# A change to a kernel

A Trainium2 kernel in raw Bass. Each change is traced through the code before it is run; then its result is given, and at the end why.

## The inputs

From the reference program:

~~~python
kernel_name = 'mk_adj_ffn_d2_adj_r2_054f98'
~~~

The reference program's inputs, by name, type and shape:

~~~text
x: float32 [64, 128, 128]
adj: int32 [64, 128, 128]
L0_gnn_W: float32 [128, 128]
L0_gnn_a: float32 [256]
L0_ffn_router_w1: float32 [128, 64]
L0_ffn_router_b1: float32 [64]
L0_ffn_router_w2: float32 [64, 6]
L0_ffn_router_b2: float32 [6]
L0_ffn_expert_w1: float32 [6, 128, 128]
L0_ffn_expert_b1: float32 [6, 128]
L0_ffn_expert_w2: float32 [6, 128, 128]
L0_ffn_expert_b2: float32 [6, 128]
L0_ffn_expert_w3: float32 [6, 128, 128]
L0_ffn_expert_b3: float32 [6, 128]
L1_gnn_W: float32 [128, 128]
L1_gnn_a: float32 [256, 1]
L1_ffn_Wr: float32 [128, 8]
L1_ffn_br: float32 [8]
L1_ffn_W1: float32 [8, 128, 256]
L1_ffn_b1: float32 [8, 256]
L1_ffn_W2: float32 [8, 256, 128]
L1_ffn_b2: float32 [8, 128]
L1_ffn_gamma: float32 [128]
L1_ffn_beta: float32 [128]
~~~

## The kernel

This version passes the check below. Parts that the changes do not touch are left out, as marked.

~~~python
import concourse.bass as bass
from concourse import mybir
F32 = mybir.dt.float32
F32R = mybir.dt.float32r
BF16 = mybir.dt.bfloat16
I32 = mybir.dt.int32
U32 = mybir.dt.uint32
ALU = mybir.AluOpType
ACT = mybir.ActivationFunctionType
AX = mybir.AxisListType.X
P = 128
NG = 64
GG = 4
N = NG // GG
GW = GG * P
E0 = 6
RH = 64
E1 = 8
# ... lines 19 to 25 left out
CAPACITY = float(-(-NG * P * 5 // (4 * E1)))
# ... lines 27 to 37 left out
def settle(eng, sem, value=1):
# ... lines 39 to 41 left out
def tiles(ap):
    return ap.rearrange("p (t d) -> p t d", t=GG)
# ... lines 44 to 71 left out
def norm_root(st, p, eps, minus_half, g, rstd_used):
    p.wait_ge(st["var_ready"], g + 1)
    p.tensor_tensor(st["vare"][:, :], st["mv"][:, :, 1], eps[:, :], ALU.add).then_inc(st["vare_ready"], 1)
# ... lines 75 to 77 left out
def norm_shift(st, p, minus_one, g):
    p.wait_ge(st["rstd_ready"], g + 1)
    p.tensor_tensor(st["shift0"][:, :], st["mv"][:, :, 0], st["rstd"][:, :], ALU.mult).then_inc(st["shift_step"], 1)
# ... lines 81 to 99 left out
    def sem(what):
        return nc.alloc_semaphore(name + "_" + what)
# ... lines 102 to 111 left out
    st["src"] = sb("src", P, BF16)
# ... lines 113 to 158 left out
def attn_pe_rows(st, pe, identb, g):
    pe.wait_ge(st["split_step"], 4 * g + 4)
    pe.transpose(st["bank"].bitcast(BF16)[:, 0:P], st["src"][:, :], identb[:, :]).then_inc(st["rows_done"], 1)
# ... lines 162 to 206 left out
def attn_act_elu(st, a, g):
    a.wait_ge(st["y_ready"], g + 1)
    a.activation(st["lk"][:, :], st["y"][:, :], ACT.Exp).then_inc(st["yexp_ready"], 1)
    a.wait_ge(st["yexp_ready"], g + 1)
    a.activation(st["lk"][:, :], st["lk"][:, :], ACT.Relu, bias=1.0, scale=-1.0).then_inc(st["yneg_ready"], 1)
# ... lines 212 to 219 left out
def attn_dve_max(st, v, g):
# ... lines 221 to 225 left out
    v.tensor_reduce(st["nm"][:, :], tiles(st["lk"][:, :]), AX, ALU.max, negate=True).then_inc(st["nm_ready"], 1)
def attn_dve_y(st, v, g):
    v.wait_ge(st["agg_done"], g + 1)
    v.reciprocal(st["rsum"][:, :], st["parts"][:, :, 0]).then_inc(st["rsum_ready"], 1)
# ... lines 230 to 236 left out
def attn_pool_split(st, p, zero, g):
    p.wait_ge(st["wh_ready"], g + 1)
    need(p, st["rows_done"], g)
    p.tensor_tensor(part_of(st, 0), scores_of(st), zero[:, :, :], ALU.add).then_inc(st["split_step"], 1)
    p.wait_ge(st["split_step"], 4 * g + 1)
    p.tensor_tensor(st["rest"][:, :, :], scores_of(st), part_of(st, 0), ALU.subtract).then_inc(st["split_step"], 1)
    p.wait_ge(st["split_step"], 4 * g + 2)
    p.tensor_tensor(part_of(st, 1), st["rest"][:, :, :], zero[:, :, :], ALU.add).then_inc(st["split_step"], 1)
    p.wait_ge(st["split_step"], 4 * g + 3)
    p.tensor_tensor(part_of(st, 2), st["rest"][:, :, :], part_of(st, 1), ALU.subtract).then_inc(st["split_step"], 1)
def attn_pool_residual(st, p, x, src, const_ready, g):
    settle(p, const_ready)
    p.wait_ge(st["elu_ready"], g + 1)
    p.tensor_tensor(x[:, cols(g)], src, st["prT"][:, :], ALU.add).then_inc(st["x_ready"], 1)
def build(nc, A, out):
    def sb(name, shape, dt=F32):
        return nc.alloc_sbuf_tensor(name, shape, dt)
    def sem(name):
        return nc.alloc_semaphore(name)
    bank = [nc.alloc_psum_tensor("bank%d" % b, [P, GW], F32)[:, :] for b in range(4)]
    wide = nc.alloc_psum_tensor("wide", [P, 4 * GW], F32)
    bank += [wide[:, b * GW:(b + 1) * GW] for b in range(4)]
    b_h2, b_h1, b_out, b_pool, b_at0, b_parts, b_at1, b_misc = bank
# ... lines 260 to 269 left out
    ident = sb("ident", [P, P])
    identb = sb("identb", [P, P], BF16)
    ones = sb("ones", [P, P])
    minus_half = sb("minus_half", [P, GG])
    minus_one = sb("minus_one", [P, GG])
    eps = sb("eps", [P, GG])
# ... lines 276 to 285 left out
    xnTh = sb("xnTh", [P, 2, GW], F32R)
# ... lines 287 to 292 left out
    w1h = sb("w1h", [P, E0 * P], F32R)
# ... lines 294 to 306 left out
    wide_w = sb("wide_w", [P, E0, GW])
    h1 = sb("h1", [P, 2, GW])
    h2 = sb("h2", [P, 2, GW])
    h2w = sb("h2w", [P, 2, GW])
# ... lines 311 to 324 left out
    W2 = sb("W2", [P, E1, FF])
    msum = sb("msum", [P, NG])
    wr = sb("wr", [P, E1])
    br = sb("br", [NG, E1])
    gamma = sb("gamma", [P, P])
    beta = sb("beta", [P, P])
    hd = sb("hd", [NG, 12, E1])
    top8 = sb("top8", [NG, 8])
    top8i = sb("top8i", [NG, 8], U32)
    pairs = sb("pairs", [NG, 4])
    diag = sb("diag", [NG, 4, NG])
# ... lines 336 to 338 left out
    b2e = sb("b2e", [E1, P])
    expert = sb("expert", [NG, E1])
    gates = sb("gates", [NG, 2, E1])
    gatesT = sb("gatesT", [E1, NG])
    bmix = sb("bmix", [NG, P])
    b1col = sb("b1col", [P, FC, E1])
    w1c = mask[:, :].bitcast(F32).rearrange("p (s k f) -> p s k f", s=SLOT, k=2)
    w_dram = nc.dram_tensor("w_scratch", (2, E0, GW), F32).ap()
    w1r = wide_w[:, 2:E0, :].rearrange("p a b -> p (a b)").rearrange("p (e f) -> p e f", e=E1)
# ... lines 348 to 354 left out
    fin = [at1["pr"], at1["prT"]]
# ... lines 356 to 398 left out
    xnT3_ready = sem("xnT3_ready")
    msum_done = sem("msum_done")
    msum_ready = sem("msum_ready")
    res_normed = sem("res_normed")
    head_pe = sem("head_pe")
# ... lines 404 to 409 stand in the diff
    bmix_stored = sem("bmix_stored")
    bmix_loaded = [sem("bmix_loaded%d" % q) for q in range(2)]
    w1_resident = sem("w1_resident")
    w1_loaded = [sem("w1_loaded%d" % q) for q in range(SLOT)]
# ... lines 414 to 420 left out
    fin_ready = sem("fin_ready")
    stored = [sem("stored%d" % q) for q in range(2)]
# ... lines 423 to 434 left out
    def chosen(engine, first, count):
        return nc.values_load_multi_w_load_instructions(
            gidx[0:1, bass.ds(first * 2, 2 * count)], engines=(engine,), min_val=0, max_val=E1 - 1,
# ... lines 438 to 447 left out
    with nc.Block() as block:
        @block.sync
        def _(sp):
            xg = A["x"].rearrange("(g t) p d -> g p t d", t=GG)
            ag = A["adj"].rearrange("(g t) p d -> g p t d", t=GG)
            def load_late():
# ... lines 454 to 456 left out
                with nc.allow_non_contiguous_dma(reason="bias columns, once"):
# ... lines 458 to 460 left out
                sp.dma_start(b2e[:, :], A["L1_ffn_b2"]).then_inc(late_loaded, 16)
# ... lines 462 to 465 left out
            def load(g, par):
                settle(sp, const_ready)
                need(sp, x_loaded, 16 * g)
                sp.dma_start(tiles(x[:, cols(g)]), xg[g] if isinstance(g, int) else
                             xg[bass.ds(g, 1)].rearrange("a p t d -> p (a t) d")).then_inc(x_loaded, 16)
                if par >= 0:
# ... lines 472 to 474 left out
                    sp.dma_start(tiles(xin[:, par, :]), xg[g] if isinstance(g, int) else
# ... lines 476 to 479 left out
                sp.dma_start(tiles(adj_in[:, max(par, 0), :]), ag[g] if isinstance(g, int) else
# ... lines 481 to 511 left out
            def load_w1(g, par, first=0, count=GG):
                picked = chosen(mybir.EngineType.SP, GG * g + first, count)
                for t in range(first, first + count):
                    slot = GG * par + t
                    need(sp, up_done, GG * g + t + 1 - SLOT)
                    for k in range(2):
                        sp.dma_start(w1c[:, slot, k, :], A["L1_ffn_W1"][bass.ds(picked[2 * (t - first) + k], 1)]
                                     .rearrange("a d f -> d (a f)")).then_inc(w1_loaded[slot], 16)
            def load_bmix(g, par):
                settle(sp, const_ready)
                need(sp, res_normed, g - 1)
                sp.dma_start(wide_w[:, par, :], bmix_dram[bass.ds(g * GG, GG), :].rearrange("g d -> (g d)")
# ... lines 524 to 535 stand in the diff
                load_bmix(g, 0)
                load_w1(g + 1, 1)
                load_bmix(g + 1, 1)
        @block.gpsimd
        def _(p):
            p.memset(b3[:, :], 0.0).then_inc(b3_zero, 1)
            p.memset(ident[:, :], 0.0).then_inc(const_step, 1)
# ... lines 543 to 545 left out
            for m in (ident, identb):
# ... lines 547 to 551 left out
            p.memset(eps[:, :], EPS).then_inc(const_ready, 1)
            p.memset(minus_one[:, :], -1.0).then_inc(const_ready, 1)
            p.memset(ones[:, :], 1.0).then_inc(const_ready, 1)
# ... lines 555 to 557 left out
            p.memset(at0["src"][:, :], 0.0).then_inc(spread_step, 1)
            p.memset(at1["src"][:, :], 0.0).then_inc(spread_step, 1)
# ... lines 560 to 576 left out
            def expert_numbers():
                for e in range(E1):
                    p.memset(expert[:, e:e + 1], float(e)).then_inc(bmix_step, 1)
            def body(i, i0):
                if live("attn0", i0):
                    attn_pool_split(at0, p, zero, i + 2)
                if i0 == 0:
                    norm_root(rn, p, eps, minus_half, 1, rn["xn_ready"])
                if live("attn1", i0):
                    norm_root(at1["norm"], p, eps, minus_half, i - 1, at1["wh_ready"])
# ... lines 587 to 592 left out
                if live("pool", i0):
                    g = i - 2
                    norm_root(pn, p, eps, minus_half, g, pn["xn_ready"])
                    norm_shift(pn, p, minus_one, g)
                    p.tensor_copy(rstd3[:, bass.ds(g * GG, GG)], pn["rstd"][:, :])
                if live("norm0", i0):
                    norm_root(at0["norm"], p, eps, minus_half, i + 3, at0["wh_ready"])
                if live("route", i0, 1) and i0 != -LEAD["route"]:
                    norm_root(rn, p, eps, minus_half, i + 2, rn["xn_ready"])
                if i0 == -LEAD["norm0"]:
                    later_constants()
                if i0 == 1 - LEAD["norm0"]:
# ... lines 605 to 610 stand in the diff
                if g0 > 0:
                    norm_root(fn, p, eps, minus_half, g - 1, fn["xn_ready"])
                    norm_shift(fn, p, minus_one, g - 1)
                need(p, fin_ready, g - 1)
                p.tensor_tensor(tiles(xb[par][:, :]), tiles(x[:, cols(g)]),
                                beta[:, :].unsqueeze(1).broadcast_to([P, GG, P]), ALU.add).then_inc(xb_ready, 1)
            def finish(g, par):
                p.wait_ge(fn["xn_ready"], g + 1)
                p.tensor_tensor(tiles(sm[par][:, :]), tiles(sm[par][:, :]),
                                gamma[:, :].unsqueeze(1).broadcast_to([P, GG, P]), ALU.mult)\
                    .then_inc(scaled_ready, 1)
            for g in range(4):
                group(g, g, g % 2)
# ... lines 624 to 631 stand in the diff
                a.dma_start(at0["a"][:, :], A["L0_gnn_a"].rearrange("(t p) -> p t", p=P)).then_inc(early_loaded, 16)
                a.dma_start(at1["a"][:, :], A["L1_gnn_a"].rearrange("(t p) a -> p (t a)", p=P))\
                    .then_inc(early_loaded, 16)
                a.dma_start(rb1[:, :], A["L0_ffn_router_b1"].unsqueeze(1)).then_inc(small_loaded, 16)
# ... lines 636 to 647 left out
            a.activation(at0["nm"][:, :], eps[:, :], ACT.Copy)
            def relu2(n, e):
                a.wait_ge(l2_done, n + 1)
                need(a, h2w_ready, n - 1)
                a.activation(h2[:, e % 2, :], b_h2[:, :], ACT.Relu, bias=b2[:, e:e + 1]).then_inc(h2_ready, 1)
            def relu1(n, e):
                a.wait_ge(l1_done, n + 1)
                a.activation(h1[:, e % 2, :], b_h1[:, :], ACT.Relu, bias=b1[:, e:e + 1]).then_inc(h1_ready, 1)
            def x_tile(g):
                return lambda t: x[:, bass.ds(g * GW + t * P, P)]
            def buf_tile(buf):
                return lambda t: buf[:, t * P:(t + 1) * P]
            def pooled(g):
                a.wait_ge(p_xnT_done, g + 1)
                for t in range(GG):
                    m = bass.ds(g * GG + t, 1)
                    last = a.activation(xnT3[:, bass.ds(g * GW + t * P, P)], b_pool[:, t * P:(t + 1) * P],
                                        ACT.Copy, accum_out=msum[:, m])
                last.then_inc(xnT3_ready, 1)
            def body(i, i0):
# ... lines 668 to 683 left out
                def route_high(g, par):
                    a.wait_ge(r_xnT_done, g + 1)
                    need(a, l1_done, (g - 1) * E0)
                    a.activation(xnTh[:, par, :], b_misc[:, :], ACT.Copy).then_inc(xnTh_ready, 1)
# ... lines 688 to 691 left out
                if last(i0):
                    for q in range(2):
                        h = slice(2 * q * P, 2 * (q + 1) * P)
                        a.wait_ge(at1["y_ready"], N + q)
                        a.activation(at1["lk"][:, h], at1["y"][:, h], ACT.Exp).then_inc(at1["yexp_ready"], 1)
                        a.wait_ge(at1["yexp_ready"], N + q)
                        a.activation(at1["lk"][:, h], at1["lk"][:, h], ACT.Relu, bias=1.0, scale=-1.0)\
# ... lines 699 to 703 left out
                def route_relu(g):
                    a.wait_ge(rh_done, g + 1)
                    need(a, lg_done, g)
                    a.activation(rh[0:RH, :], b_misc[0:RH, :], ACT.Relu, bias=rb1[:, :]).then_inc(rh_ready, 1)
# ... lines 708 to 723 left out
                if route:
                    a.wait_ge(route_step, ROUTE * (i + 1) + 2)
                    a.activation(pe0[:, :, :], lgd[:, :, :], ACT.Exp).then_inc(pe0_ready, 1)
# ... lines 727 to 734 left out
                if route:
                    a.wait_ge(route_step, ROUTE * (i + 1) + 5)
                    a.activation(pq[:, :, :], pd[:, :, :], ACT.Exp).then_inc(pq_ready, 1)
# ... lines 738 to 742 left out
                if i0 == -LEAD["route"]:
                    a.wait_ge(wrow_done, 1)
                    a.activation(wrow[:, :], b_misc[0:KB, 0:P], ACT.Copy).then_inc(wrow_ready, 1)
# ... lines 746 to 766 left out
            rounds(a, body)
            a.wait_ge(msum_done, 1)
            a.activation(msum[:, NG - GG:NG], b_pool[:, 0:GG], ACT.Copy).then_inc(msum_ready, 1)
            a.wait_ge(head_dve, 2)
# ... lines 771 to 781 stand in the diff
                for j in range(2 * FC):
                    k, c = j // FC, j % FC
                    s = slice(j * P, (j + 1) * P)
                    last = a.activation(hid[t][:, s], up_bank[t][:, s], ACT.Gelu,
                                        bias=b1col[:, c, bass.ds(experts[k], 1)])
                last.then_inc(gelu_ready, 1)
            outg = out.rearrange("(g t) p d -> g p t d", t=GG)
            def store(g, par):
                settle(a, const_ready)
                a.wait_ge(fin_ready, g + 1)
                dst = outg[g] if isinstance(g, int) else outg[bass.ds(g, 1)].rearrange("a p t d -> p (a t) d")
                a.dma_start(dst, tiles(fin[par][:, :])).then_inc(stored[par], 16)
            def group(g, g0, par):
                picked = chosen(mybir.EngineType.Activation, GG * g, GG)
                if g0 == 0:
                    a.wait_ge(w1_resident, 16)
                    for t in range(2):
# ... lines 799 to 804 stand in the diff
                        norm_apply_act(fn, a, buf_tile(sm[par]), buf_tile(sm[par]), g - 2)
                    if t == 2 and g0 > 2:
                        store(g - 3, 1 - par)
            a.wait_ge(gidx_ready, 1)
            for g in range(4):
                group(g, g, g % 2)
            with a.Fori(4, N - 1, 2) as g:
                group(g, 4, 0)
# ... lines 813 to 824 stand in the diff
        def _(v):
            for j, at in enumerate((at0, at1)):
                v.wait_ge(wT_done, j + 1)
                v.tensor_copy(at["wT"][:, :], at["bank"][:, 0:P]).then_inc(wT_ready, 1)
# ... lines 829 to 834 left out
            def split_w1():
# ... lines 836 to 838 left out
                v.tensor_copy(w1h[:, :], raw).then_inc(split_step, 1)
                v.tensor_copy(rw1h[:, :], h2[:, 0, 0:RH]).then_inc(split_step, 1)
                v.wait_ge(split_step, 3)
                v.tensor_tensor(w1l[:, :], raw, w1h[:, :].bitcast(F32), ALU.subtract).then_inc(split_step, 1)
                v.tensor_tensor(rw1l[:, :], h2[:, 0, 0:RH], rw1h[:, :].bitcast(F32), ALU.subtract)\
                    .then_inc(split_step, 1)
            def split_b3():
# ... lines 846 to 848 left out
                v.tensor_reduce(rowtile[:, :], tilemark[:, :, :], AX, ALU.max).then_inc(split_step, 1)
                v.tensor_copy(b3h[:, :], b3[:, :]).then_inc(split_step, 1)
                v.wait_ge(split_step, 7)
                v.tensor_tensor(b3l[:, :], b3[:, :], b3h[:, :].bitcast(F32), ALU.subtract).then_inc(split_step, 1)
                v.wait_ge(split_step, 8)
                for t in range(GG):
                    v.tensor_scalar(b3x[0:64, t, :], b3h[0:64, :].bitcast(F32), rowtile[0:64, t:t + 1], None, ALU.mult)
                    v.tensor_scalar(b3x[64:KB, t, :], b3l[64:KB, :], rowtile[64:KB, t:t + 1], None, ALU.mult)\
                        .then_inc(split_step, 1)
            def x_tile(g):
                return lambda t: x[:, bass.ds(g * GW + t * P, P)]
            def buf_tile(buf):
                return lambda t: buf[:, t * P:(t + 1) * P]
            def make_mask(g, par):
                v.wait_ge(adj_loaded, 16 * g + 16)
                v.tensor_scalar(mask[:, cols(g)], adj_in[:, par, :], 0.0, MASKED, ALU.is_le, ALU.mult)\
                    .then_inc(mask_ready, 1)
            def weigh(n, g, e):
# ... lines 867 to 869 left out
                v.tensor_tensor(h2w[:, e % 2, :], h2[:, e % 2, :], wide_w[:, e, :], ALU.mult).then_inc(h2w_ready, 1)
            def route_first(g):
                base = ROUTE * g
                v.wait_ge(lg_done, g + 1)
                lg = b_misc[:, 0:GG * E0].rearrange("p (t e) -> p t e", t=GG)
                v.tensor_reduce(lgmx[:, :], lg, AX, ALU.max).then_inc(route_step, 1)
                v.wait_ge(route_step, base + 1)
                v.tensor_tensor(lgd[:, :, :], lg, lgmx[:, :].unsqueeze(2).broadcast_to([P, GG, E0]),
                                ALU.subtract).then_inc(route_step, 1)
            def route_rank(g):
                base = ROUTE * g
                v.wait_ge(pe0_ready, g + 1)
                v.tensor_reduce(psum_[:, :], pe0[:, :, :], AX, ALU.add).then_inc(route_step, 1)
                v.wait_ge(route_step, base + 3)
                v.reciprocal(prc[:, :], psum_[:, :]).then_inc(route_step, 1)
                v.wait_ge(route_step, base + 4)
                v.scalar_tensor_tensor(pd[:, :, :], pe0[:, :, :], -1.0,
                                       prc[:, :].unsqueeze(2).broadcast_to([P, GG, E0]), ALU.add, ALU.mult)\
                    .then_inc(route_step, 1)
                v.scalar_tensor_tensor(lifted[:, :, :], pe0[:, :, :], LIFT,
                                       prc[:, :].unsqueeze(2).broadcast_to([P, GG, E0]), ALU.mult, ALU.mult)\
# ... lines 891 to 894 left out
                v.tensor_tensor(over[:, :, :, :], other, mine, ALU.subtract).then_inc(route_step, 1)
# ... lines 896 to 900 left out
                v.tensor_reduce(rank[:, :], over[:, :, :, :].rearrange("p t a b -> p (t a) b"), AX, ALU.add)\
                    .then_inc(route_step, 1)
            def route_weights(g):
# ... lines 904 to 906 left out
                v.scalar_tensor_tensor(pqs[:, :, :].rearrange("p t e -> p (t e)"), rank[:, :], 2.0,
                                       pq[:, :, :].rearrange("p t e -> p (t e)"), ALU.is_lt, ALU.mult)\
                    .then_inc(route_step, 1)
                v.wait_ge(route_step, base + 10)
                v.tensor_reduce(qsum[:, :], pqs[:, :, :], AX, ALU.add).then_inc(route_step, 1)
                v.wait_ge(route_step, base + 11)
                v.reciprocal(qrc[:, :], qsum[:, :]).then_inc(route_step, 1)
                v.wait_ge(route_step, base + 12)
                need(v, wrow_done, g)
                v.tensor_tensor(wgt[:, :, 0:KW].rearrange("p q (e t) -> p q t e", t=GG),
                                pqs[:, :, :].unsqueeze(1).broadcast_to([P, 3, GG, E0]),
                                qrc[:, :].unsqueeze(1).unsqueeze(3).broadcast_to([P, 3, GG, E0]), ALU.mult)\
                    .then_inc(route_step, 1)
            def weight_rows(g):
# ... lines 921 to 924 left out
                v.tensor_copy(wrow[:, :], b_misc[0:KB, 0:P]).then_inc(wrow_ready, 1)
# ... lines 926 to 935 left out
            def body(i, i0):
# ... lines 937 to 951 left out
                if live("experts", i0, -1):
                    v.wait_ge(l3_done, i * E0)
                    need(v, at1["x_ready"], i - 2)
                    v.tensor_tensor(xe[:, (i0 + 1) % 2, :], b_out[:, :], x[:, cols(i - 1)], ALU.add)\
                        .then_inc(x_experts_ready, 1)
                if last(i0):
                    v.wait_ge(at1["agg_done"], N)
                    v.reciprocal(at1["rsum"][:, :], at1["parts"][:, :, 0]).then_inc(at1["rsum_ready"], 1)
                    v.wait_ge(at1["rsum_ready"], N)
                    for q in range(2):
                        t2 = slice(2 * q, 2 * q + 2)
                        v.tensor_tensor(tiles(at1["y"][:, :])[:, t2, :], at1["parts"][:, t2, 1:P + 1],
                                        at1["rsum"][:, t2].unsqueeze(2).broadcast_to([P, 2, P]), ALU.mult)\
# ... lines 965 to 969 left out
                def route_low(g, par):
                    v.wait_ge(xnTh_ready, g + 1)
                    v.tensor_tensor(xnTl[:, par, :], b_misc[:, :], xnTh[:, par, :].bitcast(F32),
                                    ALU.subtract).then_inc(xnTl_ready, 1)
# ... lines 974 to 981 left out
                if live("attn1", i0, -1):
                    if last(i0):
                        for q in range(2):
                            h = slice(2 * q * P, 2 * (q + 1) * P)
                            xh = slice((N - 1) * GW + 2 * q * P, (N - 1) * GW + 2 * (q + 1) * P)
                            v.wait_ge(at1["yneg_ready"], N + q)
                            v.scalar_tensor_tensor(at1["prT"][:, h], at1["lk"][:, h], -1.0, at1["y"][:, h], ALU.mult,
                                                   ALU.max).then_inc(at1["elu_ready"], 1)
                            v.wait_ge(at1["elu_ready"], N + q)
                            v.tensor_tensor(x[:, xh], xe[:, i0 % 2, h], at1["prT"][:, h], ALU.add)\
# ... lines 992 to 1030 left out
                if attn0:
# ... lines 1032 to 1034 left out
                    v.tensor_tensor(x[:, cols(i + 2)], x[:, cols(i + 2)], at0["prT"][:, :], ALU.add)\
# ... lines 1036 to 1047 left out
            count = [0]
            def step(ins):
                count[0] += 1
                ins.then_inc(head_dve, 1)
# ... lines 1052 to 1102 stand in the diff
                need(v, scaled_ready, g - 1)
                need(v, fin_ready, g - 1)
                for t in range(GG):
                    s = slice(t * P, (t + 1) * P)
                    last = v.scalar_tensor_tensor(sm[par][:, s], down_bank[par][t // 2][:, (t % 2) * 2 * P:(t % 2) * 2 * P + P],
                                                  gw[:, bass.ds(GG * g + t, 1)], res[par][:, s], ALU.mult, ALU.add)
                last.then_inc(mixed, 1)
                v.wait_ge(mixed, g + 1)
                for t in range(GG):
                    s = slice(t * P, (t + 1) * P)
                    last = v.scalar_tensor_tensor(sm[par][:, s], down_bank[par][t // 2][:, (t % 2) * 2 * P + P:(t % 2) * 2 * P + 2 * P],
                                                  gw[:, bass.ds(GG * g + t + NG, 1)], sm[par][:, s], ALU.mult, ALU.add)
# ... lines 1115 to 1118 left out
            def residual(g, par):
# ... lines 1120 to 1123 left out
                for q in range(GG):
                    m = bass.ds(g * GG + q, 1)
                    last = v.scalar_tensor_tensor(res[par][:, q * P:(q + 1) * P], x_tile(g)(q), rstd3[:, m],
                                                  wide_w[:, par, q * P:(q + 1) * P], ALU.mult, ALU.add)
                last.then_inc(res_normed, 1)
            def finish(g, par):
                v.wait_ge(scaled_ready, g + 1)
                v.wait_ge(xb_ready, g + 1)
                need(v, stored[par], 8 * (g - par))
                v.tensor_tensor(fin[par][:, :], sm[par][:, :], xb[par][:, :], ALU.add).then_inc(fin_ready, 1)
            def group(g, g0, par):
                residual(g, par)
                if g0 > 0:
                    tail_sum(g - 1, 1 - par)
                if g0 > 1:
                    finish(g - 2, par)
# ... lines 1140 to 1144 left out
            def last_sum(q):
                t2 = range(2 * q, 2 * q + 2)
                v.wait_ge(down_done, GG * (N - 1) + 2 * q + 2)
                for t in t2:
                    s = slice(t * P, (t + 1) * P)
                    half = v.scalar_tensor_tensor(sm[1][:, s], down_bank[1][q][:, (t % 2) * 2 * P:(t % 2) * 2 * P + P],
                                                  gw[:, GG * (N - 1) + t:GG * (N - 1) + t + 1], res[1][:, s], ALU.mult,
                                                  ALU.add)
                half.then_inc(mixed, 1)
                v.wait_ge(mixed, N + q)
                for t in t2:
                    s = slice(t * P, (t + 1) * P)
                    m = GG * (N - 1) + t + NG
                    half = v.scalar_tensor_tensor(sm[1][:, s], down_bank[1][q][:, (t % 2) * 2 * P + P:(t % 2) * 2 * P + 2 * P],
                                                  gw[:, m:m + 1], sm[1][:, s], ALU.mult, ALU.add)
# ... lines 1160 to 1166 left out
            v.wait_ge(fin_ready, N - 2)
# ... lines 1168 to 1176 left out
            v.wait_ge(fn["var_ready"], N)
            for t in range(GG):
                s = slice(t * P, (t + 1) * P)
                centred = v.scalar_tensor_tensor(sm[1][:, s], sm[1][:, s], fn["mv"][:, t, 0:1], gamma[:, :],
# ... lines 1181 to 1186 stand in the diff
            for q in range(2):
                for t in range(2 * q, 2 * q + 2):
                    s = slice(t * P, (t + 1) * P)
# ... lines 1190 to 1196 stand in the diff
                for _ in range(count):
                    pe.matmul(bank[:, 0:2 * P], identb[:, :], spread[:, 0, 0:2, :].rearrange("p t d -> p (t d)"),
                              start=True, stop=True, skip_group_check=True)
            def busy_fill(i0, count):
                if -LEAD["attn0"] <= i0 < 0:
                    busy(b_pool, count)
            def busy_drain(i0, count):
                if i0 >= N:
                    busy(b_h1, count)
            pe.wait_ge(const_ready, 3)
            for _ in range(24):
                pe.matmul(b_pool[:, 0:P], identb[:, :], identb[:, :], start=True, stop=True, skip_group_check=True)
            pe.wait_ge(early_loaded, EARLY)
            for at in (at0, at1):
                pe.transpose(at["bank"][:, 0:P], at["w"][:, 0:P], ident[:, :]).then_inc(wT_done, 1)
# ... lines 1212 to 1219 left out
            def layer1(n, g, par, e):
                ws = slice(e * P, (e + 1) * P)
                pe.matmul(b_h1[:, :], w1h[:, ws], xnTh[:, par, :], start=True, stop=False)
                pe.matmul(b_h1[:, :], w1l[:, ws], xnTh[:, par, :], start=False, stop=False)
                pe.matmul(b_h1[:, :], w1h[:, ws], xnTl[:, par, :], start=False, stop=True)\
# ... lines 1225 to 1229 left out
            def bias3(g):
                pe.wait_ge(wrow_low, g + 1)
                need(pe, x_experts_ready, g)
                pe.matmul(b_out[:, :], wrows[:, :], b3x[:, :, :].rearrange("p t d -> p (t d)"), start=True, stop=False,
                          skip_group_check=True)
            def layer3(n, e):
                pe.wait_ge(h2w_ready, n + 1)
                for t in range(GG):
                    s = slice(t * P, (t + 1) * P)
                    last = pe.matmul(b_out[:, s], h2w[:, e % 2, s], w3[:, e, :], start=False,
                                     stop=(e == E0 - 1), skip_group_check=True)
                last.then_inc(l3_done, 1)
            def weights_transpose(g):
                pe.wait_ge(route_step, ROUTE * (g + 1))
                pe.transpose(b_misc[0:KB, 0:P], wgt[:, :, :].rearrange("p r c -> p (r c)")[:, 0:KB], ident[:, :])\
                    .then_inc(wrow_done, 1)
            def route_transpose(i, i0):
                pe.wait_ge(rn["xn_ready"], i + 2)
                need(pe, wrow_ready, i + 1)
                for t in range(GG):
                    q = slice(t * P, (t + 1) * P)
                    last = pe.transpose(b_misc[:, q], r_xn[:, q], ident[:, :])
                last.then_inc(r_xnT_done, 1)
            def route_hidden(g, par):
                pe.wait_ge(xnTh_ready, g + 1)
                pe.wait_ge(xnTl_ready, g + 1)
                pe.matmul(b_misc[0:RH, :], rw1h[:, :], xnTh[:, par, :], start=True, stop=False)
                pe.matmul(b_misc[0:RH, :], rw1l[:, :], xnTh[:, par, :], start=False, stop=False)
                pe.matmul(b_misc[0:RH, :], rw1h[:, :], xnTl[:, par, :], start=False, stop=True)\
                    .then_inc(rh_done, 1)
            def route_logits(g):
                pe.wait_ge(rh_ready, g + 1)
                for t in range(GG):
                    last = pe.matmul(b_misc[:, t * E0:(t + 1) * E0], rh[:, t * P:(t + 1) * P], rw2[:, :],
                                     start=True, stop=True)
                last.then_inc(lg_done, 1)
            def pool_transpose(i, i0):
                g = i - 2
                pe.wait_ge(pn["xn_ready"], g + 1)
                need(pe, xnT3_ready, g)
                for t in range(GG):
                    q = slice(t * P, (t + 1) * P)
                    last = pe.transpose(b_pool[:, q], p_xn[:, q], ident[:, :])
                last.then_inc(p_xnT_done, 1)
            def body(i, i0):
# ... lines 1275 to 1290 left out
                if live("attn1", i0, -1):
                    attn_pe_transpose_probs(at1, pe, ident, i - 2)
# ... lines 1293 to 1319 left out
                if attn1:
                    busy_drain(i0, 3)
                    attn_pe_transpose_x(at1, pe, ident, xe[:, (i0 + 1) % 2, :], i - 1, x_experts_ready, i)
# ... lines 1323 to 1343 left out
                if attn0:
                    busy_fill(i0, 16 if i0 == -LEAD["attn0"] else 0)
                    attn_pe_transpose_probs(at0, pe, ident, i + 2)
# ... lines 1347 to 1368 left out
                if last(i0):
                    busy_drain(i0, 44)
                    need(pe, xnT3_ready, N - 1)
                    pe.matmul(b_pool[:, 0:GG], ident[:, :], zero[:, :, 0], start=True, stop=False, skip_group_check=True)
                    pe.wait_ge(pn["rstd_ready"], N)
                    for t in range(GG):
                        pe.matmul(b_pool[:, t:t + 1], x[:, (N - 1) * GW + t * P:(N - 1) * GW + (t + 1) * P],
                                  pn["rstd"][:, t:t + 1], start=False, stop=False, skip_group_check=True)
                    pe.wait_ge(pn["shift_step"], 2 * N)
                    pe.matmul(b_pool[:, 0:GG], ones[:, :], pn["shift"][:, :], start=False, stop=True,
                              skip_group_check=True).then_inc(msum_done, 1)
                if i0 == -LEAD["route"]:
                    weights_transpose(0)
                if live("attn0", i0, 1):
                    busy_fill(i0, 5)
                    if i0 == -LEAD["norm0"]:
                        pe.wait_ge(wc_ready, 1)
                        attn_pe_transpose_x(at0, pe, ident, x, 0, x_loaded, 16)
                        pe.wait_ge(wc_ready, 2)
                    else:
                        attn_pe_transpose_x(at0, pe, ident, xin[:, (i0 + 1) % 2, :], i + 3, xin_loaded, 16 * (i + 3))
# ... lines 1390 to 1405 left out
            pe.matmul(b_misc[0:NG, 0:E1], msum[:, :], wr[:, :], start=True, stop=True).then_inc(head_pe, 1)
            pe.wait_ge(pn["xn_ready"], N)
            for t in range(GG):
                q = slice(t * P, (t + 1) * P)
                last_t = pe.transpose(b_at0[:, q], p_xn[:, q], ident[:, :])
            last_t.then_inc(p_xnT_done, 1)
# ... lines 1412 to 1435 stand in the diff
                pe.wait_ge(w1_loaded[slot], 16 * g_even + 32)
                for j in range(2 * FC):
                    k, c = j // FC, j % FC
                    last = pe.matmul(up_bank[t][:, j * P:(j + 1) * P], w1c[:, slot, k, c * P:(c + 1) * P],
                                     xnT3[:, bass.ds(m * P, P)], start=True, stop=True, skip_group_check=True)
                last.then_inc(up_done, 1)
            def down(m, gpar, t, experts):
                pe.wait_ge(gelu_ready, m + 1)
                for k in range(2):
                    at = (2 * (t % 2) + k) * P
                    for c in range(FC):
                        j = FC * k + c
                        last = pe.matmul(down_bank[gpar][t // 2][:, at:at + P], hid[t][:, j * P:(j + 1) * P],
                                         W2[:, bass.ds(experts[k], 1), c * P:(c + 1) * P].rearrange("p a d -> p (a d)"),
                                         start=(c == 0), stop=(c == FC - 1), skip_group_check=True)
                last.then_inc(down_done, 1)
            def group(g, g0, gpar):
                g_even = g - gpar
                early = 2 if g0 > 0 else 0
                picked = chosen(mybir.EngineType.PE, GG * g - early, 2 + early)
                pairs_of = [picked[2 * q:2 * q + 2] for q in range(2 + early)]
                for t in range(GG):
# ... lines 1458 to 1467 stand in the diff
                group(g, g, g % 2)
            with pe.Fori(4, N - 1, 2) as g:
                group(g, 4, 0)
                group(g + 1, 5, 1)
# ... lines 1472 to 1492 left out
~~~

## The check

Each version is built for the chip and then run in the instruction-level simulator with its race detector on. The run must end, and the outputs must be finite and agree with the reference within bounds. A version can fail by a data race, a semaphore race, a deadlock, NaN or inf, wrong values, a read of memory that it has not written, or a refusal by the build. The simulator fills memory that was never written with NaN and refuses most reads of bytes that still belong to an earlier tile.

## Change 1, to the kernel above

~~~diff
--- before.py
+++ after.py
@@ -404,6 +404,7 @@
     head_act = sem("head_act")
     head_dve = sem("head_dve")
     head_diag = sem("head_diag")
+    head_scaled = sem("head_scaled")
     gw_ready = sem("gw_ready")
     gidx_ready = sem("gidx_ready")
     bmix_step = sem("bmix_step")
@@ -524,12 +525,12 @@
                              .partition_broadcast(P)).then_inc(bmix_loaded[par], 16)
             sp.wait_ge(gidx_ready, 1)
             load_w1(0, 0, 2, 2)
+            load_w1(1, 1, 0, 1)
             sp.wait_ge(bmix_step, E1 + 3)
             sp.dma_start(bmix_dram[:, :], bmix[:, :]).then_inc(bmix_stored, 16)
-            load_w1(1, 1, 0, 2)
+            load_w1(1, 1, 1, 3)
             sp.wait_ge(bmix_stored, 16)
             load_bmix(0, 0)
-            load_w1(1, 1, 2, 2)
             load_bmix(1, 1)
             with sp.Fori(2, N - 1, 2) as g:
                 load_w1(g, 0)
@@ -605,6 +606,7 @@
                     expert_numbers()
             rounds(p, body)
             p.wait_ge(late_loaded, LATE)
+            p.wait_ge(gidx_ready, 1)
             def group(g, g0, par):
                 if g0 > 1:
                     finish(g - 2, par)
@@ -624,8 +626,8 @@
             with p.Fori(4, N - 1, 2) as g:
                 group(g, 4, 0)
                 group(g + 1, 5, 1)
+            finish(N - 2, 0)
             norm_root(fn, p, eps, minus_half, N - 1, fn["xn_ready"])
-            finish(N - 2, 0)
         @block.scalar
         def _(a):
             with nc.allow_non_contiguous_dma(reason="bias columns, once"):
@@ -771,11 +773,12 @@
             a.activation(hd[:, 3, :], hd[:, 0, :], ACT.Exp, bias=hd[:, 2, 0:1]).then_inc(head_act, 1)
             a.wait_ge(p_xnT_done, N)
             a.activation(xnT3[:, cols(N - 1)], b_at0[:, :], ACT.Copy).then_inc(xnT3_ready, 1)
-            a.wait_ge(head_dve, 9)
-            a.activation(hd[:, 8, :], hd[:, 6, :], ACT.Exp, bias=hd[:, 2, 0:1]).then_inc(head_act, 1)
-            a.wait_ge(head_dve, 15)
+            a.wait_ge(head_dve, 7)
+            a.activation(hd[:, 8, :], hd[:, 6, :], ACT.Exp).then_inc(head_act, 1)
+            a.wait_ge(head_dve, 8)
+            a.activation(hd[:, 9, :], top8[:, :], ACT.Exp).then_inc(head_act, 1)
+            a.wait_ge(head_dve, 13)
             a.activation(hd[:, 11, 0:2], hd[:, 10, 0:2], ACT.Exp).then_inc(head_act, 1)
-            a.activation(hd[:, 10, 2:4], eps[0:NG, 0:2], ACT.Gelu)
             def gelus(m, t, experts):
                 a.wait_ge(up_done, m + 1)
                 need(a, down_done, m - 3)
@@ -799,6 +802,7 @@
                         for k in range(2):
                             a.activation(w1c[:, t, k, :], w1r[:, bass.ds(picked[2 * t + k], 1), :]
                                          .rearrange("p a f -> p (a f)"), ACT.Copy).then_inc(w1_loaded[t], 16)
+                    a.activation(hd[:, 10, 2:4], eps[0:NG, 0:2], ACT.Gelu)
                 for t in range(GG):
                     gelus(GG * g + t, t, picked[2 * t:2 * t + 2])
                     if t == 1 and g0 > 1:
@@ -813,12 +817,11 @@
                 group(g + 1, 5, 1)
             store(N - 3, 1)
             norm_apply_act(fn, a, buf_tile(sm[0]), buf_tile(sm[0]), N - 2)
+            store(N - 2, 0)
             for q in range(2):
-                a.wait_ge(fin_ready, N - 1 + q)
+                a.wait_ge(fin_ready, N + q)
                 a.dma_start(outg[N - 1][:, 2 * q:2 * q + 2, :], tiles(fin[1][:, :])[:, 2 * q:2 * q + 2, :])\
                     .then_inc(stored[1], 16)
-            a.wait_ge(fin_ready, N + 1)
-            a.dma_start(outg[N - 2], tiles(fin[0][:, :])).then_inc(stored[0], 16)
             a.wait_ge(stored[0], 8 * N)
             a.wait_ge(stored[1], 8 * N + 16)
         @block.vector
@@ -1052,51 +1055,49 @@
                 v.wait_ge(head_dve, count[0])
             def h(j, w=E1):
                 return hd[:, j, 0:w]
-            def minus_max(src, j):
-                step(v.tensor_reduce(h(j, 1), src, AX, ALU.max, negate=True))
-            def softmax_end(e, dst, j, nth):
-                v.wait_ge(head_act, nth)
-                step(v.tensor_reduce(h(j, 1), e, AX, ALU.add))
-                step(v.reciprocal(h(j, 1), h(j, 1)))
-                step(v.tensor_scalar(dst, e, h(j, 1), None, ALU.mult))
-            def spread_pairs(first):
-                for q in range(first, first + 2):
-                    v.tensor_scalar(diag[:, q, :], ident[0:NG, 0:NG], pairs[:, q:q + 1], None, ALU.mult)\
-                        .then_inc(head_diag, 1)
             v.wait_ge(late_loaded, LATE)
             v.wait_ge(head_pe, 1)
             step(v.scalar_tensor_tensor(h(0), b_misc[0:NG, 0:E1], 1.0 / P, br[:, :], ALU.mult, ALU.add))
-            minus_max(h(0), 2)
-            softmax_end(h(3), h(4), 2, 1)
+            step(v.tensor_reduce(h(2, 1), h(0), AX, ALU.max, negate=True))
+            v.wait_ge(head_act, 1)
+            step(v.tensor_reduce(h(2, 1), h(3), AX, ALU.add))
+            step(v.reciprocal(h(2, 1), h(2, 1)))
+            step(v.tensor_scalar(h(4), h(3), h(2, 1), None, ALU.mult))
+            v.tensor_scalar(h(1), h(4), CAPACITY / P, None, ALU.mult).then_inc(head_scaled, 1)
+            v.wait_ge(head_scaled, 1)
             v.wait_ge(head_pe, 2)
             step(v.reciprocal(h(5), b_misc[0:NG, 0:E1]))
-            step(v.tensor_scalar(h(5), h(5), CAPACITY / P, 1.0, ALU.mult, ALU.min))
-            step(v.tensor_tensor(h(6), h(4), h(5), ALU.mult))
-            minus_max(h(6), 2)
+            step(v.scalar_tensor_tensor(h(6), h(5), P / CAPACITY, h(1), ALU.min, ALU.mult))
+            step(v.max(top8[:, :], h(6)))
+            step(v.max_index(top8i[:, :], top8[:, :], h(6)))
+            v.tensor_copy(pairs[:, 2:4], top8i[:, 0:2]).then_inc(head_diag, 1)
             v.wait_ge(head_act, 2)
-            step(v.max(top8[:, :], h(8)))
-            step(v.max_index(top8i[:, :], top8[:, :], h(8)))
-            v.tensor_copy(pairs[:, 2:4], top8i[:, 0:2]).then_inc(head_diag, 1)
             step(v.tensor_reduce(h(2, 1), h(8), AX, ALU.add))
             step(v.reciprocal(h(2, 1), h(2, 1)))
-            step(v.tensor_scalar(h(9, 2), top8[:, 0:2], h(2, 1), None, ALU.mult))
+            v.wait_ge(head_act, 3)
+            step(v.tensor_scalar(h(9, 2), h(9, 2), h(2, 1), None, ALU.mult))
+            step(v.tensor_scalar(h(10, 2), h(9, 2), h(9, 1), None, ALU.subtract))
             v.wait_ge(head_pe, 3)
             v.tensor_scalar(gidx[0:1, 0:2 * NG].rearrange("p (m k) -> p k m", k=2),
                             b_misc[0:1, 0:2 * NG].rearrange("p (k m) -> p k m", k=2),
                             float(E1 - 1), 0.0, ALU.min, ALU.max).then_inc(gidx_ready, 1)
-            step(v.tensor_scalar(h(10, 2), h(9, 2), h(9, 1), None, ALU.subtract))
-            softmax_end(h(11, 2), pairs[:, 0:2], 2, 3)
+            v.wait_ge(head_act, 4)
+            step(v.tensor_reduce(h(2, 1), h(11, 2), AX, ALU.add))
+            step(v.reciprocal(h(2, 1), h(2, 1)))
+            step(v.tensor_scalar(pairs[:, 0:2], h(11, 2), h(2, 1), None, ALU.mult))
             v.wait_ge(bmix_step, E1)
             step(v.tensor_scalar(gates[:, 0, :], expert[:, :], pairs[:, 2:3], pairs[:, 0:1], ALU.is_equal, ALU.mult))
             step(v.tensor_scalar(gates[:, 1, :], expert[:, :], pairs[:, 3:4], pairs[:, 1:2], ALU.is_equal, ALU.mult))
             v.tensor_tensor(gates[:, 0, :], gates[:, 0, :], gates[:, 1, :], ALU.add).then_inc(bmix_step, 1)
-            spread_pairs(0)
+            for q in range(2):
+                v.tensor_scalar(diag[:, q, :], ident[0:NG, 0:NG], pairs[:, q:q + 1], None, ALU.mult)\
+                    .then_inc(head_diag, 1)
             v.wait_ge(head_pe, 4)
-            v.tensor_copy(gatesT[:, :], b_h1[0:E1, 0:NG]).then_inc(bmix_step, 1)
+            v.tensor_copy(gatesT[:, :], b_misc[0:E1, GW // 2:GW // 2 + NG]).then_inc(bmix_step, 1)
             v.wait_ge(head_pe, 5)
             v.tensor_copy(gw[:, :], b_at1[:, 0:2 * NG]).then_inc(gw_ready, 1)
             v.wait_ge(head_pe, 6)
-            v.tensor_copy(bmix[:, :], b_at0[0:NG, 0:P]).then_inc(bmix_step, 1)
+            v.tensor_copy(bmix[:, :], b_misc[0:NG, GW // 2 + NG:GW // 2 + NG + P]).then_inc(bmix_step, 1)
             def tail_sum(g, par):
                 v.wait_ge(down_done, GG * g + GG)
                 v.wait_ge(res_normed, g + 1)
@@ -1181,6 +1182,7 @@
                                                  ALU.subtract, ALU.mult)
             centred.then_inc(mixed, 1)
             v.wait_ge(mixed, N + 2)
+            finish(N - 2, 0)
             v.wait_ge(fn["rstd_ready"], N)
             v.wait_ge(xb_ready, N)
             v.wait_ge(stored[1], 8 * (N - 2))
@@ -1190,7 +1192,6 @@
                     half = v.scalar_tensor_tensor(fin[1][:, s], sm[1][:, s], fn["rstd"][:, t:t + 1], xb[1][:, s],
                                                   ALU.mult, ALU.add)
                 half.then_inc(fin_ready, 1)
-            finish(N - 2, 0)
         @block.tensor
         def _(pe):
             def busy(bank, count):
@@ -1412,24 +1413,26 @@
             pe.wait_ge(head_dve, 5)
             pe.matmul(b_misc[0:NG, 0:E1], ones[0:NG, 0:NG], hd[:, 4, :], start=True, stop=True)\
                 .then_inc(head_pe, 1)
-            for j in range(24):
-                pe.matmul(b_h1[:, 0:P], w1h[:, (j % E0) * P:(j % E0 + 1) * P], xnTh[:, 0, 0:P], start=True, stop=True,
-                          skip_group_check=True)
+            busy(b_h1, 3)
             pe.wait_ge(head_diag, 1)
             for k in range(2):
                 last_t = pe.matmul(b_misc[0:1, k * NG:(k + 1) * NG], pairs[:, 2 + k:3 + k], ident[0:NG, 0:NG],
                                    start=True, stop=True, skip_group_check=True)
             last_t.then_inc(head_pe, 1)
-            busy(b_h1, 6)
-            pe.wait_ge(bmix_step, E1 + 1)
-            pe.matmul(b_h1[0:E1, 0:NG], gates[:, 0, :], ident[0:NG, 0:NG], start=True, stop=True).then_inc(head_pe, 1)
-            pe.wait_ge(head_diag, 3)
-            pe.matmul(b_at1[:, 0:2 * NG], ones[0:NG, :], diag[:, 0:2, :].rearrange("p a b -> p (a b)"),
-                      start=True, stop=True).then_inc(head_pe, 1)
-            pe.wait_ge(bmix_step, E1 + 2)
-            pe.matmul(b_at0[0:NG, 0:P], gatesT[:, :], b2e[:, :], start=True, stop=True).then_inc(head_pe, 1)
+            busy(b_h1, 8)
+            pe.wait_ge(xnT3_ready, N)
             pe.wait_ge(gidx_ready, 1)
-            pe.wait_ge(bmix_step, E1 + 3)
+            def gates_rows():
+                pe.wait_ge(bmix_step, E1 + 1)
+                pe.matmul(b_misc[0:E1, GW // 2:GW // 2 + NG], gates[:, 0, :], ident[0:NG, 0:NG], start=True,
+                          stop=True, skip_group_check=True).then_inc(head_pe, 1)
+                pe.wait_ge(head_diag, 3)
+                pe.matmul(b_at1[:, 0:2 * NG], ones[0:NG, :], diag[:, 0:2, :].rearrange("p a b -> p (a b)"),
+                          start=True, stop=True, skip_group_check=True).then_inc(head_pe, 1)
+            def bias_rows():
+                pe.wait_ge(bmix_step, E1 + 2)
+                pe.matmul(b_misc[0:NG, GW // 2 + NG:GW // 2 + NG + P], gatesT[:, :], b2e[:, :], start=True, stop=True,
+                          skip_group_check=True).then_inc(head_pe, 1)
             def up(m, slot, g_even):
                 t = slot % GG
                 need(pe, gelu_ready, m - 3)
@@ -1458,10 +1461,15 @@
                     up(GG * g + t, GG * gpar + t, g_even)
                     if t < 2 and g0 > 0:
                         down(GG * g + t - 2, 1 - gpar, t + 2, pairs_of[t])
+                    if t == 1 and g0 == 0:
+                        gates_rows()
                     if t == 2:
                         need(pe, sum_ready, g - 1)
                     if t == 2 and g0 == 0:
+                        bias_rows()
+                    if t == 2 and g0 == 1:
                         pe.wait_ge(gw_ready, 1)
+                        pe.wait_ge(bmix_step, E1 + 3)
                     if t >= 2:
                         down(GG * g + t - 2, gpar, t - 2, pairs_of[t - 2 + early])
             for g in range(4):
~~~

### Trace

1. Hunks in order.
 - New semaphore `head_scaled`.
 - SP splits `load_w1(1,1,…)` into 1 + 3 tiles around the `bmix` store.
 - Pool waits `gidx_ready` before its groups, and at the tail `finish(N-2,0)` precedes `norm_root`.
 - ACT has three head Exps (`hd` 8, 9, 11) with new counts, the Gelu warm-up moves into group 0, and the tail stores are reordered.
 - The DVE head is rewritten (`hd` rows 1, 2, 5, 6, 9, 10, `top8`, `pairs`). The gate and bias results now come from `b_misc` columns 256:320 and 320:448.
 - DVE `finish(N-2,0)` moves before the last group's final halves.
 - PE head matmuls move into group 0 as `gates_rows` and `bias_rows`, and the `gw_ready` and `bmix_step` waits move to group 1, t=2.

2. `head_dve` count by hand. h0=1, negated max=2, sum=3, reciprocal=4, h4=5, reciprocal h5=6, h6=7, `v.max`=8, `max_index`=9, sum=10, reciprocal=11, h9=12, h10=13, sum=14, reciprocal=15, pairs=16, gates=17 and 18. ACT waits 7 (reads h6), 8 (reads `top8`) and 13 (reads h10). PE waits 5 (reads h4). Each matches its producer.

3. `head_act` count: h3=1, h8=2, h9=3, h11=4. DVE waits 1 before summing h3, 2 before summing h8, 3 before scaling h9 in place, and 4 before summing h11. ACT's eight-wide write of row 9 is complete before DVE rewrites columns 0:2. Row 2 is now ACT's bias only for h3, whose completion is `head_act` 1, ahead of step 3's overwrite. The new Exps use no bias from row 2.

4. Is row 1 read before it is written? `v.tensor_scalar(h(1), …).then_inc(head_scaled, 1)` is followed by `wait_ge(head_scaled, 1)`, which matters since the Trainium skill's VectorE page says the DRAIN does not protect a same-engine read-after-write. The wait is present. The semaphore has one increment and one waiter.

5. Values. CAPACITY = 64*128*5/32 = 1280, so CAPACITY/P = 10. Old: h6 = h4*min(10/s, 1). New: min(1/s, 0.1)*10*h4, the same product. h6 is at most 1, so Exp without the max shift cannot overflow, and the ratio exp(top)/sum exp is unchanged. Taking max over h6 instead of over its Exp keeps the order. Writing h9 from `top8` gives the top two Exps. The result agrees to rounding.

6. `head_pe`: msum=1, ones=2, pairs=3, gates=4, diag=5, bias=6. DVE waits 2, 3, 4, 5, 6 in that order. The pairs matmul overwrites `b_misc` after `head_diag` 1, which follows DVE's reciprocal of `b_misc`. `gates_rows` comes after `gidx_ready`, so DVE's read of row 0 of that bank is over. `bias_rows` waits `bmix_step` E1+2, the increment of the gatesT copy from the same bank. The different columns alone would not suffice, but these waits keep PE and DVE apart.

7. Can later PE work hit `b_misc` or `b_at1` while DVE reads them? Between `gates_rows` and group 1 t=2, PE writes `up_bank[0..3]` and `down_bank[0][0..1]`. `down_bank[1]` is first written at group 1 t=2, after both `gw_ready` 1 and `bmix_step` E1+3. Four up banks and four down banks take all eight. The assignment itself is among the lines left out. The placement is safe if `b_at1` and `b_misc` form `down_bank[1]`, and the moved waits sit exactly at that first use. No printed line contradicts it.

8. The removed PE waits carried other orderings. `b_at0` is read by ACT into `xnT3`; the new `pe.wait_ge(xnT3_ready, N)` covers both that bank and the operand of `up`. `gidx_ready` is still waited before `chosen`. `gw` is read by DVE `tail_sum(0)` after `down_done` 4, which no longer comes behind PE's explicit `gw_ready` wait. Question: is the DVE write of `gw` ordered before it? The bmix copy follows it on the same FIFO engine and increments `bmix_step` to E1+3. SP waits that value, stores `bmix`, loads it back, and `residual(0)` consumes `wide_w[:, 0, :]`; its wait line is left out, but `residual` is untouched. That chain closes the read.

9. Deadlock around the head. PE `up(0)` and `up(1)` need slots 0 and 1 from ACT, which waits `gidx_ready` and `w1_resident`. `gates_rows` needs E1+1 = 9, from DVE after `head_act` 4, independent of `up`. `up(2)` needs slot 2, issued by SP right after `gidx_ready`. `bias_rows` needs 10, DVE's gatesT copy after `head_pe` 4. SP blocks on 11 only after slots 2, 3 and 4 are issued, and 11 needs only `bias_rows`. Group 1's slots 5 to 7 follow. No cycle appears. `up(3)` needs `gelu_ready` from the first tile, which ACT supplies.

10. SP indices. `load_w1(1,1,0,1)` reads gidx 8:10 into slot 4. `load_w1(1,1,1,3)` reads 10:16 with `picked[2*(t-1)+k]`, slots 5 to 7. Each slot still gets 32 increments. Registers loaded total 4+2+6 = 12, as in 4+4+4.

11. Gelu warm-up: it writes `hd[:, 10, 2:4]`, disjoint from columns 0:2 and on the same ACT queue. `busy(b_h1, …)` writes a bank the removed loop also wrote, from operands already used in the drain rounds.

12. Tail counts. DVE has `fin_ready` 62 before. `finish(62)` makes 63, the halves 64 and 65. ACT: `store(62,0)` waits 63, then q waits 64 and 65. In `finish(62)`, `stored[0]` must reach 8*62 = 496 = 31 stores, groups 0 to 60, the last issued in group 63 at t=2. The final waits are `stored[0]` 512 = 32*16 and `stored[1]` 528 = 31*16+32.

13. Tail order. Pool `finish(62)` waits `xn_ready` 63, given by ACT's `norm_apply_act(N-2)`, which depends on root and shift done in Pool's group 63. Then `norm_root(63)` waits `var_ready` 64, raised by DVE before its `finish`. DVE `finish(62)` waits `scaled_ready` 63 and only then `rstd_ready` 64. ACT's `store(N-2)` follows its apply. The chain runs forward with no loop.

14. Pool's extra `gidx_ready` wait needs DVE's head, whose Pool inputs, the constants and expert numbers among them, are issued earlier. It closes.

15. The riskiest new access is DVE's copies from `b_misc` and `b_at1` while PE runs groups 0 and 1, closed by the waits at `if t == 2 and g0 == 1`, subject to the unprinted bank table. The counts and orders all agree, so a pass is the forecast.

Verdict before the run: it passes the check (chance of passing: 83 in 100).

### Result

The version passed the check. It also gave the right result on a Trainium2 chip.

## Why change 1 passed

A near version failed with a data race:

~~~text
PsumBankConflict: PSUM bank conflict (core 0): DVE READ(wide) and the earlier PE WRITE(wide) both use PSUM bank 6, partitions 0-31, and nothing orders them: the earlier instruction is PE instruction #2010 and engine DVE is only synchronized with PE instructions through #2005.
Prior Instruction I-6872 :  PE Matmult wait:S[bmix_step]>=10 out=[dt.float32@wide_set+1280:[[2048, 64], [1, 128]]] in=[dt.float32@b2e_set:[[128, 8], [1, 128]], dt.float32@gatesT_set:[[64, 8], [1, 64]]] start_tensor_calc=True stop_tensor_calc=True tile_size=(32, 64) tile_position=(0, 0)  update:S[head_pe]++1
[cut]
~~~

From that version to this one:

~~~diff
--- before.py
+++ after.py
@@ -1098,5 +1098,5 @@
             v.tensor_copy(gw[:, :], b_at1[:, 0:2 * NG]).then_inc(gw_ready, 1)
             v.wait_ge(head_pe, 6)
-            v.tensor_copy(bmix[:, :], b_at1[0:NG, GW // 2:GW // 2 + P]).then_inc(bmix_step, 1)
+            v.tensor_copy(bmix[:, :], b_misc[0:NG, GW // 2 + NG:GW // 2 + NG + P]).then_inc(bmix_step, 1)
             def tail_sum(g, par):
                 v.wait_ge(down_done, GG * g + GG)
@@ -1432,5 +1432,5 @@
             def bias_rows():
                 pe.wait_ge(bmix_step, E1 + 2)
-                pe.matmul(b_at1[0:NG, GW // 2:GW // 2 + P], gatesT[:, :], b2e[:, :], start=True, stop=True,
+                pe.matmul(b_misc[0:NG, GW // 2 + NG:GW // 2 + NG + P], gatesT[:, :], b2e[:, :], start=True, stop=True,
                           skip_group_check=True).then_inc(head_pe, 1)
             def up(m, slot, g_even):
~~~

The easiest break was the bias matmul in `bias_rows`. It waits `bmix_step` 10, raised by DVE's gatesT copy, and the next DVE instruction, `v.tensor_copy(gw[:, :], b_at1[:, 0:2 * NG])`, may still be reading when PE starts it.

In this version the matmul writes `b_misc`, bank 7, while that copy reads `b_at1`, bank 6. DVE's last earlier read of `b_misc` is the gatesT copy, whose own completion raises `bmix_step` to 10. DVE's next read of `b_misc` waits `head_pe` 6.

The near version differs only in putting the bias product in `b_at1`. Its message shows `wide_set+1280`, that is 2*512+256, in bank 6, with `wait:S[bmix_step]>=10`. DVE was synchronized only through PE #2005, an instruction before #2010, likely the diag matmul that `head_pe` 5 reports. The message as printed does not show the DVE instruction. The code leaves the `gw` copy: the `bmix` copy, the other DVE read of `b_at1` at that point in the near version, waits `head_pe` 6, which the bias matmul itself raises.

The columns were disjoint (0:128 against 256:384), which does not help. The message and the Trainium skill's PSUM page both make the bank with its 32-partition quadrant the unit. The kernel before the change wrote this product to `b_at0`, bank 4, so it also avoided the bank that the `gw` copy reads. The near version on a chip: not run.

The trace in hindsight. Step 6 decided it: it ordered `bias_rows` against the gatesT copy in the same bank. It never named the `gw` read of bank 6.
- Step 7: "PE writes `up_bank[0..3]` and `down_bank[0][0..1]`" omits the bias matmul into `b_misc`.
- Step 9: "`up(3)` needs `gelu_ready` from the first tile"; m - 3 is 0, and m = 4 is first to need 1.
- Step 12: "DVE has `fin_ready` 62 before"; N = 64 // 4 = 16, so 14, then 15, 16, 17. The store and its waits at 63, 64 and 65 are `store(14, 0)` with 15, 16 and 17. "8*62 = 496" is 8*14 = 112, 7 stores, groups 0 to 12, the last issued in group 15; "512" is 128 = 8*16 and "528" is 144 = 7*16+32.
- Step 13: "`xn_ready` 63" and "`scaled_ready` 63" are 15, "`var_ready` 64" and "`rstd_ready` 64" are 16; `finish(62)` is `finish(14)`, and group 63 and `norm_root(63)` are number 15. The orders it gives hold.
- Step 15: "closed by the waits at `if t == 2 and g0 == 1`" misses the bank choice.

Steps 7 and 8 rested on left-out lines; the pass settles both doubts for the checker.

To carry over. When a small matmul result is moved to another PSUM bank, list every other-engine access of that bank × quadrant, disjoint columns included, and check that what the matmul has waited for shows each engine's last such access before it complete, not only the instruction before that access.
